# Equivariant graph message passing with gated, normalised node update

A Trainium2 kernel in raw Bass, and a series of changes to it. Each change is traced through the code, then its result is given.

A setup block builds the transformed node table `m.h`, prepares the weights and counts in `m.misses` whether the edge order fits the fast path; a miss selects a slower `Else` path. The fast path walks 782 quads of four 128-edge tiles in rounds of eight: gpsimd gathers source rows into a ring of 16 places in `rows`, and the tensor engine computes edge weights. The vector engine forms `prod` and `sel`, the tensor engine sums tiles and combines them into node windows, and the scalar engine copies these out and stores them in `m.agg`. SP loads finished node blocks two rounds behind and stores normalised blocks three rounds behind. Semaphores such as `rows_loaded[p]`, `prod_ready`, `tiles_summed` and `agg_stored` order the reuse of buffers between engines and DMAs.

## The inputs

The reference program's inputs, by name, type and shape:

~~~text
x: float32 [12500, 160]
src: int32 [400000]
dst: int32 [400000]
edge_attr_4: float32 [400000, 4]
edge_attr_64: float32 [400000, 64]
node_vec1: float32 [12500, 1]
L0_gnn_lin1_ws: float32 [64, 64]
L0_gnn_lin1_wv: float32 [32, 32]
L0_gnn_fc_w1: float32 [64, 64]
L0_gnn_fc_w2: float32 [64, 224]
L0_gnn_sc_ws: float32 [64, 96]
L0_gnn_sc_wv: float32 [32, 32]
L0_gnn_lin2_ws: float32 [96, 96]
L0_gnn_lin2_wv: float32 [128, 32]
~~~

## The kernel

This version passes the check below. Parts that the changes do not touch are left out, as marked.

~~~python
from contextlib import ExitStack
import numpy as np
import concourse.bass as bass
from concourse import mybir
F32 = mybir.dt.float32
I32 = mybir.dt.int32
ALU = mybir.AluOpType
ACT = mybir.ActivationFunctionType
AX = mybir.AxisListType
ds = bass.ds
P = 128
N, E = 12500, 400000
S, V, HID = 64, 32, 64
F = S + 3 * V
SO = S + V
WN = 2 * S + 3 * V
PW = 14 * V
K4 = 4
AW = F
TW = AW - P
EPS = 1e-5
TILES = 3128
EP = TILES * P
QT = 4
QUADS = TILES // QT
W = 32
W8 = 8
CHECKS = 15
RING = 8
ROUNDS = QUADS // RING
REST = QUADS - ROUNDS * RING
GROUP = 2
PRING = 4
PLACES = 2 * RING
LOOSE = 12 * RING
QE = QT * P
CH = QE // 2
E4_ROUNDS = 4
SRC_FIRST = 128
E4_FIRST = E4_ROUNDS * RING * QT
E4_PIECES = 8
E4_PIECE = (TILES - E4_FIRST) // E4_PIECES
assert E4_FIRST + E4_PIECES * E4_PIECE == TILES and REST % 2 == 0
NBLK = (N + P - 1) // P
REAL = -(-E // P)
LAST_REAL = REAL - (QUADS - 1) * QT
EARLY_QUAD = QUADS - 2
SPARE_FREE = QUADS - REST + 2
assert 0 < LAST_REAL <= QT and REST == 6 and ROUNDS == NBLK - 1
LASTN = N - (NBLK - 1) * P
CB = 4
SLOTS = 8
AGG_ROWS = 99 * P
SPARE = N + W
W_ORDER = [(64, 64), (192, 32), (160, 32), (128, 32), (0, 64)]
B5X, B4Z, B2A, B5Y, B2B, B4X, B5Z, B4Y, B3X, B1A = 0, 1, 2, 3, 4, 5, 6, 8, 9, 12
PICK = [(B3X, 1), (B2A, 1), (B5X, 2), (B5X, 1)]
LOW_AT = V * PICK[1][0]
LOW_STEP = V * (PICK[0][0] - PICK[1][0])
HIGH = V * (PICK[2][0] + 5 * PICK[2][1] - 1)
assert LOW_STEP >= AW and HIGH >= V * (PICK[3][0] + 5 * PICK[3][1])
CHUNKS = K4 * F // P
CHUNKED = NBLK // CB * CB
XW = F + 1
HCHUNKS = NBLK // CB
AHEAD = RING
XBEFORE = [9, 11, 13, 15, 17, 19, 21, 23]
WARM_UNITS = 6
UNITS = [unit for c in range(HCHUNKS + 1) for unit in [("h", c)] + [("x", j) for j in range(AHEAD) if XBEFORE[j] == c]]
assert len(XBEFORE) == AHEAD and len(UNITS) == HCHUNKS + 1 + AHEAD and AHEAD * QT <= SRC_FIRST
def unit_of(kind, c):
    return UNITS.index((kind, c))
def x_unit(n):
    return n < len(UNITS) and UNITS[n][0] == "x"
C_W = HID ** -0.5 * 16.0 ** -0.5
C_S = C_W * SO ** -0.5
C_V = C_W * P ** -0.5
# ... lines 78 to 108 left out
def setup_block(nc, io, m):
    with ExitStack() as ctx:
        def sb(name, shape, dt=F32):
            return ctx.enter_context(nc.sbuf_tensor(name, shape, dt))
        def sem(name):
            return ctx.enter_context(nc.semaphore(name))
# ... lines 115 to 157 left out
        psl = [ctx.enter_context(nc.psum_tensor(f"psl{i}", [P, 512], F32)) for i in range(2)]
        psr = [ctx.enter_context(nc.psum_tensor(f"psr{i}", [P, 512], F32)) for i in range(3)]
        psf = ctx.enter_context(nc.psum_tensor("psf", [P, 512], F32))
        pxt = ctx.enter_context(nc.psum_tensor("pxt", [P, 512], F32))
        pxz = ctx.enter_context(nc.psum_tensor("pxz", [P, 512], F32))
# ... lines 163 to 213 left out
        def _(sp):
            sp.dma_start(stage_s[:], io["lin1_ws"]).then_inc(s_lin1, 16)
            for i in range(K4):
                sp.dma_start(l1v[V * i:V * i + V, :], io["lin1_wv"]).then_inc(s_lin1, 16)
            def load_x(c, width):
                if c >= SLOTS:
                    sp.wait_ge(s_high, unit_of("h", c - SLOTS) + 1)
                    sp.sem_inc(s_tick, 1)
                sp.dma_start(xa[:, c % SLOTS, 0:width], io["xaT"][:, c * CB * P:c * CB * P + width]).then_inc(s_xin[c % SLOTS], 16)
                sp.dma_start(xz[:, c % SLOTS, :], io["xzT"][:, c * P:c * P + P]).then_inc(s_xin[c % SLOTS], 16)
            def load_dst(half):
                tiles = slice(TILES // 2 * half, TILES // 2 * half + TILES // 2)
                sp.dma_start(m.dst[:, tiles], io["dstT"][:, tiles]).then_inc(s_dst[half], 16)
                sp.dma_start(tbase[:, tiles], io["tile_base"][:, tiles].to_broadcast([P, TILES // 2])).then_inc(s_dst[half], 16)
            load_x(0, CB * P)
            sp.dma_start(a_rows[:], io["aP"]).then_inc(s_a, 16)
            sp.dma_start(m.a[:], io["aT"]).then_inc(s_a, 16)
            for c in range(1, HCHUNKS):
                load_x(c, CB * P)
                if c == 5:
                    load_dst(0)
                if c == 7:
                    load_dst(1)
                if c == 9:
                    for j in range(QT):
                        sp.dma_start(qbase[W * j:W * j + W, :], io["quad_base"][j:j + 1, :].to_broadcast([W, QUADS])).then_inc(s_bases, 16)
                    sp.dma_start(qfirst[:], io["quad_base"][0:1, :].to_broadcast([P, QUADS])).then_inc(s_bases, 16)
            load_x(HCHUNKS, rest)
            sp.dma_start(m.e4[:, 0:E4_FIRST, :], io["e4T"][:, 0:E4_FIRST, :]).then_inc(s_edge, 16)
            sp.wait_ge(s_fc, 1)
            sp.sem_inc(s_tick, 1)
            for dst, src in late:
                sp.dma_start(dst, src).then_inc(s_fcw, 16)
            sp.wait_ge(s_edge, 16)
            sp.wait_ge(s_fcw, n_fcw)
            sp.wait_ge(m.es_loaded, 16)
        @block.gpsimd
        def _(pool):
            nc.gpsimd.iota(iot[:], pattern=[[1, P]], base=0, channel_multiplier=-1).then_inc(s_iota, 1)
            nc.gpsimd.iota(iotp[:, 0, :], pattern=[[0, P // W8], [1, W8]], base=0, channel_multiplier=0).then_inc(s_iota, 1)
            nc.gpsimd.iota(iotp[:, 1, :], pattern=[[0, K4], [1, K4], [0, W8]], base=0, channel_multiplier=0).then_inc(s_iota, 1)
            nc.gpsimd.iota(iotk[:], pattern=[[1, K4]], base=0, channel_multiplier=0).then_inc(s_iota, 1)
            nc.gpsimd.iota(iotw[:], pattern=[[1, W]], base=0, channel_multiplier=0).then_inc(s_iota, 1)
            nc.gpsimd.iota(iotr[:], pattern=[[P, ROUNDS - 1]], base=P, channel_multiplier=0).then_inc(s_iota, 1)
            nc.gpsimd.iota(m.spare[:], pattern=[[1, 1]], base=SPARE, channel_multiplier=1).then_inc(s_iota, 1)
            for dst, src in loads:
                pool.dma_start(dst, src).then_inc(s_w, 16)
            pool.wait_ge(s_src, 16)
            for t in range(AHEAD * QT):
                nc.gpsimd.indirect_dma_start(
                    out=xg[:, t, :], out_offset=None, in_=io["xg"],
                    in_offset=bass.IndirectOffsetOnAxis(ap=m.src[:, t:t + 1], axis=0)).then_inc(s_xrow[t // QT], 16)
            for half in range(2):
                pool.wait_ge(s_dst[half], 32)
            nc.gpsimd.tensor_copy(m.base[:], m.dst[0:1, 0:TILES:QT])
        @block.vector
        def _(dve):
            step = [0]
            def then(ins):
                ins.then_inc(s_dve, 1)
                step[0] += 1
                dve.wait_ge(s_dve, step[0])
# ... lines 276 to 278 left out
            then(nc.vector.memset(lw1z[:], 0.0))
            dve.wait_ge(s_lin1, 80)
            nc.vector.tensor_scalar(lw1[0:S, 0:S], stage_s[:], S ** -0.5, None, ALU.mult)
            for i in range(2, K4):
                r = slice(V * i, V * i + V)
                nc.vector.tensor_scalar(lw1[r, r], l1v[r, :], V ** -0.5, None, ALU.mult)
            for i in range(K4):
                r = slice(V * i, V * i + V)
                last = nc.vector.tensor_scalar(lw1z[r, r], l1v[r, :], V ** -0.5, None, ALU.mult)
            last.then_inc(s_lw, 1)
            def high_part(n, kind, c):
                blocks = 2 if (kind, c) == ("h", HCHUNKS) else CB
# ... lines 291 to 302 left out
                nc.vector.tensor_tensor(out[:, :, P:F], psr[n % 3][:, 0:V * blocks].rearrange("p (b c) -> p b c", c=V),
                                        scale.to_broadcast([P, blocks, V]), ALU.mult).then_inc(s_highcp, 1)
            def identity():
                dve.wait_ge(s_iota, 7)
                then(nc.vector.tensor_copy(iotf[:], iot[:]))
                nc.vector.tensor_scalar(m.ident[:], iotf[:], 0.0, None, ALU.is_equal).then_inc(s_ident, 1)
                nc.vector.tensor_scalar(m.earlier[:], iotf[:], 0.0, None, ALU.is_lt)
                nc.vector.tensor_copy(m.win[:], iotw[:])
                nc.vector.tensor_copy(rowp[:], iotp[:]).then_inc(s_row, 1)
            def clear():
                nc.vector.memset(m.fc2[:], 0.0)
                nc.vector.memset(m.fc1[:], 0.0).then_inc(s_fc, 1)
                nc.vector.memset(m.w5[:], 0.0)
                then(nc.vector.memset(m.mscv[:], 0.0))
            def shift_pattern():
                dve.wait_ge(s_place, 1)
                then(nc.vector.tensor_copy(place[:, 0:2], psp))
                nc.vector.tensor_scalar(dist[:], m.win[:], place[:, 0:1], None, ALU.subtract)
                then(nc.vector.tensor_copy(far[:], iotk[:]))
                then(nc.vector.tensor_scalar(far[:], far[:], place[:, 1:2], 1e6, ALU.not_equal, ALU.mult))
                then(nc.vector.tensor_tensor(m.shift[:], dist[:].unsqueeze(1).to_broadcast([P, K4, W]),
                                             far[:].unsqueeze(2).to_broadcast([P, K4, W]), ALU.add))
                nc.vector.tensor_scalar(m.ahalf[:], m.a[:], 0.5, None, ALU.mult)
            def axis(t, r, i):
                return t[r, :].rearrange("p (d i) -> p d i", i=3)[:, :, i]
            def self_weights():
                dve.wait_ge(s_w, n_w)
                nc.vector.tensor_scalar(m.mscs[:], stage_sc[:], S ** -0.5, None, ALU.mult)
                for i in range(3):
                    r = slice(V * i, V * i + V)
                    nc.vector.tensor_scalar(axis(m.mscv, r, i), scv[r, :], V ** -0.5, None, ALU.mult)
            def lin2_weights(k):
                for n, (part, to, scale) in enumerate(lin2_rows()):
                    if n // 5 != k:
                        continue
                    r, chunk = slice(V * (n % 4), V * (n % 4) + V), m.w5[:, n // 4, :]
                    if to is None:
                        nc.vector.tensor_scalar(chunk[r, 0:SO], l2s[r, part, :], scale, None, ALU.mult)
                    else:
                        nc.vector.tensor_scalar(axis(chunk[:, SO:2 * SO], r, to), l2v[r, part, :], scale, None, ALU.mult)
            def quarter(k):
                return slice(TILES // 4 * k, TILES // 4 * k + TILES // 4)
            def local_nodes(k):
                dve.wait_ge(s_dst[k // 2], 32)
                then(nc.vector.tensor_tensor(m.local[:, quarter(k)], m.dst[:, quarter(k)], tbase[:, quarter(k)], ALU.subtract))
            def extreme(n, of, op):
                return nc.vector.tensor_reduce(ext[:, n:n + 1], of, AX.X, op)
            def window_starts():
                dve.wait_ge(s_bases, 16 * (QT + 1))
                nc.vector.tensor_tensor(m.off[:, 0, :], qbase[:], qfirst[:], ALU.subtract)
            def earlier_starts():
                nc.vector.memset(m.off[:, 1, 0:1], -1e6)
                nc.vector.tensor_tensor(m.off[:, 1, 1:QUADS], qbase[:, 0:QUADS - 1], qfirst[:, 1:QUADS], ALU.subtract)
            def window_steps():
                nc.vector.tensor_tensor(delta, qfirst[:, 1:QUADS], qfirst[:, 0:QUADS - 1], ALU.subtract)
                nc.vector.tensor_tensor(fence[:], tbase[:, (2 * RING + 1) * QT:TILES:RING * QT], iotr[:], ALU.subtract)
            def quad_reach():
                then(nc.vector.tensor_tensor(after, qbase[:, 0:QUADS - 2], qfirst[:, 2:QUADS], ALU.subtract))
            def orders():
                extreme(12, after, ALU.max)
                then(extreme(13, fence[:], ALU.min))
            def check(n, value, limit, op):
                return nc.vector.tensor_scalar(bad[:, n:n + 1], value, float(limit), None, op)
            def checks():
                limits = [(W8 - 1, 0)] * 4 + [(W - W8, 0), (W, 1), (-W8, 0)]
                for n, (most, least) in enumerate(limits):
                    check(2 * n, ext[:, 2 * n:2 * n + 1], most, ALU.is_gt)
                    check(2 * n + 1, ext[:, 2 * n + 1:2 * n + 2], least, ALU.is_lt)
                nc.vector.tensor_copy(place[:, 0:1], tbase[:, 0:1])
                nc.vector.tensor_copy(place[:, 2:3], tbase[:, EARLY_QUAD * QT:EARLY_QUAD * QT + 1])
                then(nc.vector.tensor_copy(place[:, 1:2], tbase[:, TILES - QT:TILES - QT + 1]))
                nc.vector.tensor_scalar(place[:, 0:1], place[:, 0:1], 0.0, None, ALU.is_gt)
                nc.vector.tensor_scalar(place[:, 2:3], place[:, 2:3], float((NBLK - 1) * P), None, ALU.is_lt)
                then(nc.vector.tensor_scalar(place[:, 1:2], place[:, 1:2], float(N - W), None, ALU.is_lt))
                nc.vector.tensor_reduce(bad[:, 14:15], place[:], AX.X, ALU.max).then_inc(s_bad, 1)
            def count_misses():
                dve.wait_ge(s_badn, 1)
                then(nc.vector.tensor_reduce(badn[:], psf[0:1, 0:CHECKS], AX.X, ALU.add))
                then(nc.vector.tensor_copy(m.misses[:], badn[:]))
            for n, (kind, c) in enumerate(UNITS):
# ... lines 383 to 393 left out
                if n == 0:
                    identity()
                if n == 1:
                    clear()
                if n == 3:
                    shift_pattern()
                if n == 6:
                    self_weights()
                    lin2_weights(0)
                if n == 7:
                    lin2_weights(1)
                    lin2_weights(2)
                if n == 8:
                    lin2_weights(3)
                    local_nodes(0)
                for k in range(4):
                    if k and n == 8 + 3 * k:
                        local_nodes(k)
                    if n == 9 + 3 * k:
                        extreme(2 * k, m.local[:, quarter(k)], ALU.max)
                    if n == 10 + 3 * k:
                        extreme(2 * k + 1, m.local[:, quarter(k)], ALU.min)
                if n == 20:
                    window_starts()
                if n == 21:
                    earlier_starts()
                if n == 22:
                    window_steps()
                if n == 23:
                    quad_reach()
                if n == 24:
                    extreme(8, m.off[:, 0, :], ALU.max)
                    extreme(9, m.off[:, 0, :], ALU.min)
                if n == 25:
                    extreme(10, delta, ALU.max)
                    extreme(11, delta, ALU.min)
                if n == 26:
                    orders()
                if n == 27:
                    checks()
                if n == len(UNITS) - 1:
                    count_misses()
        @block.tensor
        def _(pe):
            pe.wait_ge(s_ones, 1)
            def keep_warm(columns):
                nc.tensor.matmul(psf[:, 0:columns], ones[:], wide[:, 0:columns], start=True, stop=True)
# ... lines 441 to 443 left out
            def rows_of(n, b, width, left):
                out = psl[n % 2][0:width, P * b:P * b + P] if b < CB - 1 else psr[n % 3][0:width, P:2 * P]
                return nc.tensor.matmul(out, left[:, b * P:b * P + width], lw1[:], start=True, stop=True)
            def last_axis(n, blocks, last):
                r = slice(0, V * blocks)
                return nc.tensor.matmul(psr[n % 3][:, r], last[r, :], lw1z[r, r], start=True, stop=True)
# ... lines 450 to 457 left out
            for n, (kind, c) in enumerate(UNITS):
# ... lines 459 to 479 left out
                if blocks == CB:
                    rows_of(n, CB - 1, P, left)
                last_axis(n, blocks, last).then_inc(s_high, 1)
                if n == 2:
                    pe.wait_ge(s_row, 1)
                    for k in range(2):
                        ins = nc.tensor.matmul(psp[:, k:k + 1], rowp[:, k, :], ones[0:1, 0:1], start=True, stop=True)
                    ins.then_inc(s_place, 1)
                if n == len(UNITS) - 3:
                    pe.wait_ge(s_bad, 1)
                    nc.tensor.matmul(psf[0:1, 0:CHECKS], ones[:, 0:1], bad[:], start=True, stop=True).then_inc(s_badn, 1)
        @block.scalar
        def _(act):
            act.dma_start(m.src[:, 0:SRC_FIRST], io["srcT"][:, 0:SRC_FIRST]).then_inc(s_src, 16)
            act.dma_start(m.es[:], io["esP"][:, 0:2 * CH]).then_inc(m.es_loaded, 16)
            act.wait_ge(s_ones, 1)
            nc.scalar.activation(warm[:], ones[:, 0:1], ACT.Silu)
            act.wait_ge(s_a, 32)
            def low_half(n, kind, c):
                if kind == "h" and c >= SLOTS:
# ... lines 500 to 532 left out
def edge_block(nc, io, m):
    with ExitStack() as ctx:
        def sb(name, shape, dt=F32):
            return ctx.enter_context(nc.sbuf_tensor(name, shape, dt))
        def sem(name):
            return ctx.enter_context(nc.semaphore(name))
        es, es_loaded = m.es, m.es_loaded
        hid = sb("hid", [P, 2 * CH])
        idx = sb("idx", [P, 1], I32)
        rows, prod = m.rows, m.prod
        sel = sb("sel", [P, PRING, QT, K4, W8])
        tsum = sb("tsum", [P, 2, 512])
        shifts = sb("shifts", [P, PRING, 2, K4, W])
        aggsb = sb("aggsb", [P, 2, AW])
        ag = sb("nag", [P, K4 * AW])
        xin = sb("nxin", [P, F + 2 * P])
        turned = sb("turned", [P, CHUNKS, P])
# ... lines 550 to 564 left out
        psw = [ctx.enter_context(nc.psum_tensor(f"psw{b}", [P, QT, 256], F32)) for b in range(2)]
        psx = ctx.enter_context(nc.psum_tensor("psx", [P, 2 * CH], F32))
        pst = ctx.enter_context(nc.psum_tensor("pst_e", [P, 512], F32))
        psd = ctx.enter_context(nc.psum_tensor("psd", [P, 512], F32))
        psg = ctx.enter_context(nc.psum_tensor("psg", [P, 512], F32))
# ... lines 570 to 576 left out
        hid_summed = sem("hid_summed")
        hid_ready = sem("hid_ready")
        w_ready = sem("w_ready")
        loads_seen = sem("loads_seen")
        stores_seen = sem("stores_seen")
        rows_loaded = [sem(f"rows_loaded{p}") for p in range(PLACES)]
        pad_cleared = sem("pad_cleared")
        hot_ready = sem("hot_ready")
        prod_ready = sem("prod_ready")
        shifts_ready = sem("shifts_ready")
        tiles_summed = sem("tiles_summed")
        tsum_copied = sem("tsum_copied")
        quad_summed = sem("quad_summed")
# ... lines 590 to 633 left out
        def all_products(out, w, vec, n):
            weigh(out, w, vec, (B5X, B5Y, B5Z), S, range(0, 3), n)
            weigh(out, w, vec, (B4X, B4Y), S + V, range(0, 2), n)
            weigh(out, w, vec, (B4Z,), S + V, range(2, 3), n)
            weigh(out, w, vec, (B3X, B3X + 1, B3X + 2), S + 2 * V, range(0, 3), n)
            w2 = out[:, :, V * B2A:V * B2A + 2 * S].rearrange("p t (b s c) -> p t b s c", s=2, c=V)[:, :, :, 0, :]
            halves = "p t (b c) -> p t b c"
            nc.vector.tensor_tensor(w2, w[:, :, 0:S].rearrange(halves, c=V), vec[:, :, 0:S].rearrange(halves, c=V), ALU.mult)
            return nc.vector.tensor_tensor(out[:, :, V * B1A:V * B1A + S], w[:, :, S + 3 * V:WN], vec[:, :, 0:S], ALU.mult)
# ... lines 643 to 648 left out
        def input_bufs(o, sums, inputs, turned_sums):
            o.ag, o.xin, o.turned = sums, inputs, turned_sums
            o.xr, o.xs, o.xv = inputs[:, 0:F], inputs[0:S, F:F + P], inputs[0:3 * V, F + P:F + 2 * P]
            return o
        def psum_bufs(o, four, last, lin):
            o.four, o.last, o.lin = four, last, lin
            return o
# ... lines 656 to 661 left out
            def slots(x, z):
                return rows[:, 16 * v + x:16 * v + z, :].rearrange("p k f -> p (k f)")
# ... lines 664 to 671 left out
        def _(sp):
            miss = sp.value_load(m.misses[0:1, 0:1], min_val=0, max_val=CHECKS * P)
            def node_sums(k, width, bufs, c):
                nodes, r = ds(k * P, width), slice(0, width)
                sp.dma_start(bufs.ag[r, :], m.agg[nodes, :]).then_inc(n_in[c], 16)
            def node_inputs(k, width, bufs, c):
                nodes, r = ds(k * P, width), slice(0, width)
                sp.dma_start(bufs.xin, io["xN"][ds(k * P, P), :]).then_inc(n_in[c], 16)
            def node_load(k, width, bufs, c, free):
                if free:
                    sp.wait_ge(n_res, k)
                sp.sem_inc(loads_seen, 1)
                node_sums(k, width, bufs, c)
                node_inputs(k, width, bufs, c)
            def node_store(k, width, bufs):
                sp.wait_ge(n_norm, k + 1)
                sp.sem_inc(loads_seen, 1)
                sp.dma_start(io["out"][ds(k * P, width), :], bufs.yn[0:width, :]).then_inc(n_out, 16)
            def round_of(R, quads, loading, storing):
                if loading:
                    sp.wait_ge(agg_stored[0], 16 * ((RING // 2) * R + 1))
                    sp.sem_inc(loads_seen, 1)
                    node_load(R - 2, P, main, 0, storing)
                if quads < RING:
                    sp.wait_ge(prod_ready, SPARE_FREE)
                    sp.sem_inc(loads_seen, 1)
                    node_inputs(NBLK - 2, P, spare[0], 1)
                    node_inputs(NBLK - 1, LASTN, spare[1], 2)
                    sp.wait_ge(agg_stored[1], 16 * (EARLY_QUAD // 2))
                    sp.sem_inc(loads_seen, 1)
                    node_sums(NBLK - 2, P, spare[0], 1)
                if storing and quads == RING:
                    node_store(R - 3, P, main)
            def load_sources():
                sp.dma_start(m.src[:, SRC_FIRST:TILES], io["srcT"][:, SRC_FIRST:TILES]).then_inc(src_loaded, 16)
            with sp.If(miss == 0):
                load_sources()
                round_of(2, RING, True, False)
                with sp.Fori(3, ROUNDS) as R:
                    round_of(R, RING, True, True)
                round_of(ROUNDS, REST, True, True)
                for b in range(2):
                    sp.wait_ge(agg_stored[b], 16 * (QUADS // 2))
                sp.sem_inc(loads_seen, 1)
                node_sums(NBLK - 1, LASTN, spare[1], 2)
                node_store(ROUNDS - 3, P, main)
# ... lines 718 to 721 left out
            with sp.Else():
                load_sources()
                sp.wait_ge(g_zero, 1)
                with sp.Fori(0, AGG_ROWS // P) as b:
                    sp.dma_start(m.agg[ds(b * P, P), :], gsum[:]).then_inc(g_cleared, 16)
                sp.wait_ge(g_cleared, 16 * (AGG_ROWS // P))
                def tile(q, u, first):
                    if not first:
                        sp.wait_ge(g_added, 16 * (QT * q + u))
                        sp.sem_inc(loads_seen, 1)
                    h = S * (u % 2)
                    sp.dma_start(es[0:S, 0:P], io["esP"][h:h + S, ds(q * CH + P * (u // 2), P)]).then_inc(g_es, 16)
                    sp.dma_start(dstrow[:], io["dst"][ds(QT * q + u, 1), :].to_broadcast([P, P])).then_inc(g_dst, 16)
                for u in range(QT):
                    tile(0, u, u == 0)
                with sp.Fori(1, QUADS) as q:
                    for u in range(QT):
                        tile(q, u, False)
                sp.wait_ge(g_added, 16 * TILES)
                node_load(0, P, main, 0, False)
                with sp.Fori(1, NBLK - 1) as k:
# ... lines 743 to 749 left out
        def _(pool):
            miss = pool.value_load(m.misses[0:1, 0:1], min_val=0, max_val=CHECKS * P)
            for c in range(len(m.h_stored)):
                pool.wait_ge(m.h_stored[c], m.h_stores[c])
                pool.sem_inc(stores_seen, 1)
            def gather(q, j, summed):
                p = q % PLACES
                if summed:
                    pool.wait_ge(tiles_summed, summed)
                t = q * QT + j
                if t == SRC_FIRST:
                    pool.wait_ge(src_loaded, 16)
                nc.gpsimd.indirect_dma_start(
                    out=rows[:, p * QT + j, :], out_offset=None, in_=m.h,
                    in_offset=bass.IndirectOffsetOnAxis(ap=m.src[:, t:t + 1], axis=0)).then_inc(rows_loaded[p], 16)
            def freed(q):
                if q < 2 * PLACES:
                    return max(0, q - PLACES + 1)
                if q % GROUP:
                    return 0
                return q - PLACES + GROUP if q < LOOSE else q - 2
            with pool.If(miss == 0):
                for q in range(AHEAD, QUADS):
                    for j in range(QT if q < QUADS - 1 else LAST_REAL):
                        gather(q, j, freed(q) if j == 0 else 0)
            with pool.Else():
                with pool.Fori(0, TILES) as t:
                    pool.wait_ge(g_idx, t + 1)
                    pool.sem_inc(g_seen, 1)
                    nc.gpsimd.indirect_dma_start(
                        out=rows[:, 0, :], out_offset=None, in_=m.h,
                        in_offset=bass.IndirectOffsetOnAxis(ap=idx[:, 0:1], axis=0)).then_inc(g_rows, 16)
                    pool.wait_ge(g_copy, t + 1)
                    pool.sem_inc(g_seen, 1)
                    nc.gpsimd.indirect_dma_start(
                        out=m.agg, out_offset=bass.IndirectOffsetOnAxis(ap=row[:, 0:1], axis=0),
                        in_=gsum[:], in_offset=None, compute_op=ALU.add).then_inc(g_added, 16)
        @block.scalar
        def _(act):
            miss = act.value_load(m.misses[0:1, 0:1], min_val=0, max_val=CHECKS * P)
            def load(r):
                act.dma_start(es[:], io["esP"][:, ds(r * (2 * CH), 2 * CH)]).then_inc(es_loaded, 16)
            def load_edges(q):
                if q == 0:
# ... lines 794 to 796 left out
                tiles = slice(E4_FIRST + q * E4_PIECE, E4_FIRST + (q + 1) * E4_PIECE)
                act.dma_start(m.e4[:, tiles, :], io["e4T"][:, tiles, :]).then_inc(e4_loaded, 16)
            def activate(r, free, following):
                act.wait_ge(hid_summed, r + 1)
# ... lines 801 to 805 left out
            def copy_out(q, i, b, free):
                act.wait_ge(quad_summed, q + 1)
                if free:
                    act.wait_ge(agg_stored[b], 16 * i)
                for k in range(K4):
                    r = slice(W * k, W * k + W)
# ... lines 812 to 814 left out
            def load_bases(R, quads):
                act.load(bases[0:quads], m.base[0:1, ds(R * RING, quads)])
            def store(q, i, b, u, free):
# ... lines 818 to 820 left out
                if b:
                    act.wait_ge(agg_stored[0], 16 * (i + 1))
                elif free:
                    act.wait_ge(agg_stored[1], 16 * i)
                act.sem_inc(stores_seen, 1)
                act.dma_start(m.agg[ds(at, W), :].rearrange("n (k c) -> k n c", k=K4),
                              aggsb[:, b, :]).then_inc(agg_stored[b], 16)
            def copy_tiles(q, b):
                act.wait_ge(tiles_summed, q + 1)
                nc.scalar.activation(tsum[:, b, 0:PW], pst[:, 0:PW], ACT.Copy).then_inc(tsum_copied, 1)
            def node_copy(k, width, bufs):
                act.wait_ge(n_turned, 2 * k + 1)
                src = bufs.four.rearrange("p (c n) -> p c n", c=4)[:, :, 0:width]
                nc.scalar.activation(bufs.turned[:, 0:4, 0:width], src, ACT.Copy).then_inc(n_freed, 1)
            def node_copy_last(k, width, bufs):
                act.wait_ge(n_turned, 2 * k + 2)
                nc.scalar.activation(bufs.turned[:, 4, 0:width], bufs.last[:, 0:width], ACT.Copy).then_inc(n_freed, 1)
            def node_gates(k, width, bufs):
                r, col = slice(0, width), ds(k, 1)
# ... lines 840 to 842 left out
                nc.scalar.activation(bufs.tanh_g[r, :], bufs.lin[r, S:SO], ACT.Tanh, scale=m.ahalf[r, col])
                nc.scalar.activation(bufs.vec_s[r, :], bufs.lin[r, SO:2 * SO], ACT.Copy, scale=m.a[r, col]).then_inc(n_freed, 1)
            def node_std(k, width, bufs):
                act.wait_ge(n_var, k + 1)
                nc.scalar.activation(bufs.rstd[0:width, :], bufs.rstd[0:width, :], ACT.Sqrt).then_inc(n_std, 1)
            def round_of(R, quads, first, turning, gating, edges=False):
                rest = quads < RING
                for u in range(quads):
                    i, b = R * (RING // 2) + u // 2, u % 2
                    if b == 0 and not (rest and u == quads - 2):
                        activate(i + 1, True, not (rest and u == quads - 4))
                    if gating and u == 1:
                        node_gates(R - 3, P, main)
                    if turning and u == (3 if rest else 5):
                        node_copy(R - 2, P, main)
                    if turning and u == (4 if rest else 7):
                        node_copy_last(R - 2, P, main)
                    if u or not first:
                        copy_out(R * RING + u - 1, i - 1 + b, 1 - b, not first or u >= 3)
                    copy_tiles(R * RING + u, b)
                    if u or not first:
                        store(R * RING + u - 1, i - 1 + b, 1 - b, (u - 1) % RING, not first or u >= 3)
                    if rest and u == 5:
                        node_gates(R - 2, P, late)
                    if u == 0:
                        load_bases(R, quads)
                    if edges:
                        load_edges(u)
                    if gating and u == 6:
                        node_std(R - 3, P, main)
# ... lines 873 to 912 left out
        def _(dve):
            miss = dve.value_load(m.misses[0:1, 0:1], min_val=0, max_val=CHECKS * P)
            def window_hits(I, u):
                tiles = ds((I * RING + u) * QT, 2 * QT)
                nc.vector.tensor_tensor(
                    hot[:, u // 2 % 2, :, :], win.unsqueeze(1).to_broadcast([P, 2 * QT, W8]),
                    m.local[:, tiles].unsqueeze(2).to_broadcast([P, 2 * QT, W8]), ALU.is_equal).then_inc(hot_ready, 1)
            def products(I, u, tiles=QT):
                q = I * RING + u
# ... lines 922 to 928 left out
                nc.vector.tensor_tensor(
                    sel[:, q % PRING, :, :, :], hot[:, u // 2 % 2, QT * b:QT * b + QT, :].unsqueeze(2).to_broadcast([P, QT, K4, W8]),
                    m.e4[:, ds(q * QT, QT), :].unsqueeze(3).to_broadcast([P, QT, K4, W8]), ALU.mult)
                p = q % PLACES
                if tiles < QT:
                    nc.vector.memset(rows[:, QT * p + tiles:QT * p + QT, :], 0.0).then_inc(pad_cleared, 1)
                    dve.wait_ge(pad_cleared, 1)
                dve.wait_ge(w_ready, q + 1)
                if q >= AHEAD:
                    dve.wait_ge(rows_loaded[p], 16 * (QT * (q // PLACES - (p < AHEAD)) + tiles))
                vec = rows[:, QT * p:QT * p + QT, :]
                all_products(prod[:, q % PRING, :, :], psw[b], vec, QT).then_inc(prod_ready, 1)
                if q >= PRING:
                    dve.wait_ge(quad_summed, q - PRING + 1)
                nc.vector.tensor_tensor(
                    shifts[:, q % PRING, :, :, :].rearrange("p h k n -> p h (k n)"),
# ... lines 945 to 947 left out
            def node_residual(k, width, bufs, following):
# ... lines 949 to 951 left out
                if following:
                    dve.wait_ge(n_norm, k)
                nc.vector.tensor_scalar(bufs.gate[r, :], bufs.tanh_g[r, :], 0.5, 0.5, ALU.mult, ALU.add).then_inc(n_gate, 1)
                nc.vector.tensor_tensor(bufs.y[r, 0:S], bufs.act_s[r, :], bufs.xr[r, 0:S], ALU.add)
                dve.wait_ge(n_gate, k + 1)
                nc.vector.tensor_tensor(vec, bufs.vec_s[r, :].rearrange("p (d i) -> p d i", i=3),
                                        bufs.gate[r, :].unsqueeze(2).to_broadcast([width, V, 3]), ALU.mult).then_inc(n_mul, 1)
                dve.wait_ge(n_mul, k + 1)
                nc.vector.tensor_tensor(bufs.y[r, S:F], bufs.y[r, S:F], bufs.xr[r, S:F], ALU.add).then_inc(n_res, 1)
# ... lines 961 to 968 left out
            def node_variance(k, width, bufs):
                dve.wait_ge(n_aggr, k + 1)
                nc.vector.tensor_scalar(bufs.rstd[0:width, :], bufs.aggr[0:width, 1:2], EPS, None, ALU.add).then_inc(n_var, 1)
            def node_normalise(k, width, bufs, stored):
                r = slice(0, width)
# ... lines 974 to 978 left out
                dve.wait_ge(n_rstd, k + 1)
                nc.vector.tensor_scalar(bufs.yn[r, :], bufs.y[r, :], bufs.aggr[r, 0:1], bufs.rstd[r, :], ALU.subtract, ALU.mult).then_inc(n_norm, 1)
            def node_finish(k, width, bufs, following):
                node_residual(k, width, bufs, following)
# ... lines 983 to 985 left out
            def node_all(k, width, stored):
                node_finish(k, width, main, stored)
                node_normalise(k, width, main, stored)
            def round_of(R, quads, first, finishing, stored):
                for u in range(quads):
                    products(R, u, LAST_REAL if quads < RING and u == quads - 1 else QT)
                    if finishing and u == 2:
                        node_residual(R - 3, P, main, stored)
                    if finishing and u == 3:
                        node_stats(R - 3, P, main)
                    if finishing and u == 4:
                        node_moments(R - 3, P, main)
                    if finishing and u == 5:
                        node_variance(R - 3, P, main)
                    if finishing and u == 7:
                        node_normalise(R - 3, P, main, stored)
# ... lines 1002 to 1023 left out
            with dve.Else():
# ... lines 1025 to 1027 left out
                STEPS = 6
                with dve.Fori(0, TILES) as t:
                    step = [0]
                    def then(ins):
                        ins.then_inc(g_step, 1)
                        step[0] += 1
                        dve.wait_ge(g_step, t * STEPS + step[0])
                    dve.wait_ge(g_es, 16 * (t + 1))
                    dve.wait_ge(g_dst, 16 * (t + 1))
                    nc.vector.tensor_tensor(same[:], dstrow[:], m.dst[:, ds(t, 1)].to_broadcast([P, P]), ALU.is_equal).then_inc(g_step, 1)
                    step[0] += 1
                    nc.vector.tensor_copy(idx[:, 0:1], m.src[:, ds(t, 1)]).then_inc(g_idx, 1)
                    dve.wait_ge(g_step, t * STEPS + step[0])
                    then(nc.vector.tensor_tensor(before[:], same[:], m.earlier[:], ALU.mult))
# ... lines 1042 to 1056 left out
        def _(pe):
# ... lines 1058 to 1069 left out
            def sum_tiles(q):
                pe.wait_ge(prod_ready, q + 1)
                for j in range(QT):
                    ins = nc.tensor.matmul(pst[W * j:W * j + W, 0:PW], sel[:, q % PRING, j, :, :], prod[:, q % PRING, j, :],
# ... lines 1074 to 1095 left out
                nc.tensor.matmul(bufs.last[:, 0:width], bufs.ag[0:width, 4 * P:5 * P], m.ident[0:width, 0:width], start=True,
                                 stop=True, is_transpose=True, skip_group_check=True).then_inc(n_turned, 1)
            def node_lin(k, width, bufs):
                pe.wait_ge(n_freed, 3 * k + 2)
                both, outs, outv = (bufs.lin[0:width, x:y] for x, y in ((0, 2 * SO), (0, SO), (SO, 2 * SO)))
                steps = [(both, bufs.turned[:, n, 0:width], m.w5[:, n, :]) for n in range(CHUNKS)]
                steps += [(outs, bufs.xs[:, 0:width], m.mscs[:]), (outv, bufs.xv[:, 0:width], m.mscv[:])]
                for n, (out, left, right) in enumerate(steps):
                    ins = nc.tensor.matmul(out, left, right, start=(n == 0), stop=(n == len(steps) - 1), skip_group_check=True)
                ins.then_inc(n_lin, 1)
            def keep_warm(times):
                for n in range(times):
                    nc.tensor.matmul(pst[:, 0:256], m.ident[:], tsum[:, 0, 0:256], start=True, stop=True)
            def round_of(R, quads, first, turning, gating):
                rest = quads < RING
                for u in range(quads):
                    q, i, b = R * RING + u, R * (RING // 2) + u // 2, u % 2
                    if not (rest and u == quads - 1):
                        weights(i + b, 1 - b)
                    if b == 0 and not (rest and u == quads - 2):
                        if gating and u in (0, 2):
                            pe.wait_ge(n_freed, 3 * R - (6 if u else 7))
                        if turning and u == 6:
                            pe.wait_ge(n_freed, 3 * R - 5)
                        hidden(i + 1)
                    if gating and u == 1:
                        node_lin(R - 3, P, main)
                    if turning and u == (3 if rest else 5):
                        if rest:
                            pe.wait_ge(n_freed, 3 * R - 6)
                        node_turn(R - 2, P, main, 0, 32 * (R - 1))
                    if turning and u == (4 if rest else 7):
                        node_turn_last(R - 2, P, main)
                    if u or not first:
                        combine(q - 1, 1 - b, not first or u >= 2)
                    sum_tiles(q)
                    if rest and u == 5:
                        node_lin(R - 2, P, late)
# ... lines 1134 to 1175 left out
def build(nc, io):
    with ExitStack() as ctx:
        def sb(name, shape, dt=F32):
            return ctx.enter_context(nc.sbuf_tensor(name, shape, dt))
        m = Shared()
        m.h = nc.dram_tensor("h_table", (N, F), F32).ap()
        m.agg = nc.dram_tensor("agg_table", (AGG_ROWS, K4 * AW), F32).ap()
# ... lines 1183 to 1202 left out
        m.es_loaded = ctx.enter_context(nc.semaphore("es_loaded"))
        m.rows = sb("rows", [P, PLACES * QT, F])
        m.prod = sb("prod", [P, PRING, QT, PW])
        m.h_stored = [ctx.enter_context(nc.semaphore(f"h_stored{c}")) for c in range(SLOTS)]
# ... lines 1207 to 1209 left out
def kernel(x, src, dst, edge_attr_4, edge_attr_64, node_vec1, L0_gnn_lin1_ws, L0_gnn_lin1_wv, L0_gnn_fc_w1,
# ... lines 1211 to 1215 left out
    def padded(x, row):
        return np.concatenate([x, np.repeat(row, EP - E, axis=0)])
# ... lines 1218 to 1222 left out
    def strided(x):
        rows = x.shape[0]
        return np.concatenate([x[:, :whole].reshape(rows, whole // (CB * P), P, CB).transpose(0, 1, 3, 2).reshape(rows, whole), x[:, whole:]], axis=1)
# ... lines 1226 to 1229 left out
    xN = np.zeros((NBLK, P, F + 2 * P), xT.dtype)
    xN[:, :, 0:F] = np.concatenate([x, np.zeros((NBLK * P - N, F), x.dtype)]).reshape(NBLK, P, F)
    xN[:, 0:S, F:F + P], xN[:, 0:3 * V, F + P:] = xp[:, 0:S], xp[:, S:F]
    tile_base = dst.reshape(TILES, P)[:, 0]
    arrays = {
        "xg": np.concatenate([xT.T, np.asarray(node_vec1).reshape(N, 1)], axis=1),
        "quad_base": tile_base.reshape(QUADS, QT).T,
        "xN": xN.reshape(NBLK * P, F + 2 * P), "xaT": xq[0:P], "aT": a.reshape(NBLK, P).T, "aP": strided(a[:, :whole]).reshape(CHUNKED, P).T, "xzT": xz.reshape(V, chunks, CB, P).transpose(2, 0, 1, 3).reshape(CB * V, chunks * P),
        "srcT": src.reshape(TILES, P).T, "dstT": dst.reshape(TILES, P).T, "dst": dst.reshape(TILES, P),
        "tile_base": dst.reshape(TILES, P)[:, 0:1].T,
        "e4T": e4.reshape(TILES, P, K4).transpose(1, 0, 2),
        "esP": es.reshape(QUADS, 2, 2, P, S).transpose(2, 4, 0, 1, 3).reshape(2 * S, QUADS * CH),
        "lin1_ws": L0_gnn_lin1_ws, "lin1_wv": L0_gnn_lin1_wv, "fc_w1": L0_gnn_fc_w1,
        "fc_w2": L0_gnn_fc_w2, "sc_ws": L0_gnn_sc_ws, "sc_wv": L0_gnn_sc_wv, "lin2_ws": L0_gnn_lin2_ws,
# ... lines 1244 to 1247 left out
    for name, a in arrays.items():
        a = np.ascontiguousarray(a)
        launch[f"in_{name}"] = a
        io[name] = nc.dram_tensor(f"in_{name}", a.shape, mybir.dt.from_np(a.dtype), kind="ExternalInput").ap()
    io["out"] = nc.dram_tensor("out", (N, F), F32, kind="ExternalOutput").ap()
# ... lines 1253 to 1255 left out
~~~

## The check

Each version is built for the chip and then run in the instruction-level simulator with its race detector on. The run must end, and the outputs must be finite and agree with the reference within bounds. A version can fail by a data race (a PSUM bank conflict among them), a semaphore race, a deadlock, NaN or inf, wrong values, a read of memory that it has not written, or a refusal by the build. The simulator fills memory that was never written with NaN and refuses most reads of bytes that still belong to an earlier tile.

## Change 1, to the kernel above

~~~diff
--- before.py
+++ after.py
@@ -32,6 +32,19 @@
 GROUP = 2
 PRING = 4
 PLACES = 2 * RING
+AHEAD = RING
+TRIP = 3
+TRIPS = (ROUNDS - 3) // (2 * TRIP)
+def fetched_quad(k):
+    return RING * (TRIP * k + 7) + RING - 1
+FETCHED = [fetched_quad(k) for k in range(2 * TRIPS)]
+def gathered(q):
+    if q < AHEAD:
+        return 0
+    return LAST_REAL if q == QUADS - 1 else QT - (q in FETCHED)
+BATCH = 8
+FETCH_ROWS = [(0, 24, 40), (40, 64, 88), (88, 112, P)]
+assert FETCHED[-1] < ROUNDS * RING and 2 * TRIP * RING % PLACES == 0
 LOOSE = 12 * RING
 QE = QT * P
 CH = QE // 2
@@ -63,7 +76,6 @@
 CHUNKED = NBLK // CB * CB
 XW = F + 1
 HCHUNKS = NBLK // CB
-AHEAD = RING
 XBEFORE = [9, 11, 13, 15, 17, 19, 21, 23]
 WARM_UNITS = 6
 UNITS = [unit for c in range(HCHUNKS + 1) for unit in [("h", c)] + [("x", j) for j in range(AHEAD) if XBEFORE[j] == c]]
@@ -540,6 +552,8 @@
         hid = sb("hid", [P, 2 * CH])
         idx = sb("idx", [P, 1], I32)
         rows, prod = m.rows, m.prod
+        fetched = [sb(f"fetched{b}", [P, F]) for b in range(2)]
+        fidx = sb("fetch_indices", [1, P], I32)
         sel = sb("sel", [P, PRING, QT, K4, W8])
         tsum = sb("tsum", [P, 2, 512])
         shifts = sb("shifts", [P, PRING, 2, K4, W])
@@ -580,6 +594,9 @@
         loads_seen = sem("loads_seen")
         stores_seen = sem("stores_seen")
         rows_loaded = [sem(f"rows_loaded{p}") for p in range(PLACES)]
+        fetch_idx = sem("fetch_indices_loaded")
+        handed = [sem(f"handed_over{b}") for b in range(2)]
+        fetch_rows = [sem(f"fetched_rows{b}") for b in range(2)]
         pad_cleared = sem("pad_cleared")
         hot_ready = sem("hot_ready")
         prod_ready = sem("prod_ready")
@@ -702,12 +719,53 @@
                     node_sums(NBLK - 2, P, spare[0], 1)
                 if storing and quads == RING:
                     node_store(R - 3, P, main)
+            def node_begin(R, loading, storing):
+                if loading:
+                    sp.wait_ge(agg_stored[0], 16 * ((RING // 2) * R + 1))
+                    sp.sem_inc(loads_seen, 1)
+                    node_load(R - 2, P, main, 0, storing)
+            places = [sp.alloc_register(f"source{n}") for n in range(BATCH)]
+            def fetch_indices(k, first):
+                if not first:
+                    sp.wait_ge(prod_ready, fetched_quad(k - 2) + 1)
+                    sp.sem_inc(loads_seen, 1)
+                sp.dma_start(fidx[:], io["srcR"][ds(fetched_quad(k) * QT + QT - 1, 1), :]).then_inc(fetch_idx, 16)
+                sp.wait_ge(fetch_idx, 16 * (k + 1))
+                sp.sem_inc(loads_seen, 1)
+            def fetch(b, first, last):
+                for at in range(first, last, BATCH):
+                    sp.load(places, fidx[0:1, at:at + BATCH])
+                    for n in range(BATCH):
+                        node = sp.snap(places[n], min_val=0, max_val=N - 1)
+                        sp.dma_start(fetched[b][at + n:at + n + 1, :], m.h[ds(node, 1), :]).then_inc(fetch_rows[b], 16)
+            def hand_over(k, b, trip):
+                p = FETCHED[b] % PLACES
+                sp.wait_ge(fetch_rows[b], 16 * P * (trip + 1))
+                sp.sem_inc(loads_seen, 1)
+                sp.wait_ge(prod_ready, fetched_quad(k) - PLACES + 1)
+                sp.sem_inc(loads_seen, 1)
+                sp.dma_start(rows[:, QT * p + QT - 1, :], fetched[b][:]).then_inc(handed[b], 16)
+            def trip_of(trip, first):
+                for b in range(2):
+                    k = 2 * trip + b
+                    for r in range(TRIP):
+                        R = 3 + TRIP * k + r
+                        node_begin(R, True, True)
+                        if r == 0:
+                            fetch_indices(k, first)
+                        fetch(b, FETCH_ROWS[r][0], FETCH_ROWS[r][1])
+                        node_store(R - 3, P, main)
+                        fetch(b, FETCH_ROWS[r][1], FETCH_ROWS[r][2])
+                    hand_over(k, b, trip)
             def load_sources():
                 sp.dma_start(m.src[:, SRC_FIRST:TILES], io["srcT"][:, SRC_FIRST:TILES]).then_inc(src_loaded, 16)
             with sp.If(miss == 0):
                 load_sources()
                 round_of(2, RING, True, False)
-                with sp.Fori(3, ROUNDS) as R:
+                trip_of(0, True)
+                with sp.Fori(1, TRIPS) as trip:
+                    trip_of(trip, False)
+                with sp.Fori(3 + 2 * TRIP * TRIPS, ROUNDS) as R:
                     round_of(R, RING, True, True)
                 round_of(ROUNDS, REST, True, True)
                 for b in range(2):
@@ -770,7 +828,7 @@
                 return q - PLACES + GROUP if q < LOOSE else q - 2
             with pool.If(miss == 0):
                 for q in range(AHEAD, QUADS):
-                    for j in range(QT if q < QUADS - 1 else LAST_REAL):
+                    for j in range(gathered(q)):
                         gather(q, j, freed(q) if j == 0 else 0)
             with pool.Else():
                 with pool.Fori(0, TILES) as t:
@@ -935,7 +993,9 @@
                     dve.wait_ge(pad_cleared, 1)
                 dve.wait_ge(w_ready, q + 1)
                 if q >= AHEAD:
-                    dve.wait_ge(rows_loaded[p], 16 * (QT * (q // PLACES - (p < AHEAD)) + tiles))
+                    dve.wait_ge(rows_loaded[p], 16 * sum(gathered(n) for n in range(p, q + 1, PLACES)))
+                if q in FETCHED:
+                    dve.wait_ge(handed[FETCHED.index(q) % 2], 16 * (FETCHED.index(q) // 2 + 1))
                 vec = rows[:, QT * p:QT * p + QT, :]
                 all_products(prod[:, q % PRING, :, :], psw[b], vec, QT).then_inc(prod_ready, 1)
                 if q >= PRING:
@@ -1233,6 +1293,7 @@
     tile_base = dst.reshape(TILES, P)[:, 0]
     arrays = {
         "xg": np.concatenate([xT.T, np.asarray(node_vec1).reshape(N, 1)], axis=1),
+        "srcR": src.reshape(TILES, P),
         "quad_base": tile_base.reshape(QUADS, QT).T,
         "xN": xN.reshape(NBLK * P, F + 2 * P), "xaT": xq[0:P], "aT": a.reshape(NBLK, P).T, "aP": strided(a[:, :whole]).reshape(CHUNKED, P).T, "xzT": xz.reshape(V, chunks, CB, P).transpose(2, 0, 1, 3).reshape(CB * V, chunks * P),
         "srcT": src.reshape(TILES, P).T, "dstT": dst.reshape(TILES, P).T, "dst": dst.reshape(TILES, P),
~~~

The last tile's gather for each quad in `FETCHED` moves from the gpsimd queue to per-row SP loads into `fetched[b]`, which `hand_over` copies into `rows`. Two things are to be checked: whether `fidx` and `fetched[b]` are rewritten only after their earlier contents have been read, and whether the `prod_ready`, `handed` and `rows_loaded` waits order that copy after the slot's old readers and before `all_products`.

`hand_over` waits on `fetch_rows[b]` for `16 * P * (trip + 1)`, which is all 128 row loads of that trip, and each load took its address from a register filled by `sp.load(places, ...)`. The next `fetch_indices` stands after that wait, so every read of `fidx` is over before it is rewritten. `fetched[b]` comes into use again two fetches later, behind `sp.wait_ge(prod_ready, fetched_quad(k - 2) + 1)`. Those products had waited on `handed[b]`, so the old copy has left the buffer; the first trip has no older contents.

The fetched quads are 63, 87, up to 759, alternating between places 15 and 7. For quad 63, `hand_over` waits for `prod_ready` 48: quad 47, the last user of place 15, has been gathered and read. Gpsimd gathers tiles 0 to 2 only, so `rows_loaded[15]` reaches 16 * (4 + 4 + 4 + 3) = 240, exactly the vector threshold. The wait for 16 on `handed[0]` covers tile 3. SP issues that copy after round 5, and quads 48 to 62 wait on no `handed`, so it can be reached; the later fetches repeat this every 24 quads. SP's reads of `m.h` stand behind the `agg_stored[0]` wait of round 3, which rests on gathers that gpsimd issued after its `h_stored` waits.

Verdict: it passes the check.

Result: the version passed the check.

## Change 2, to the kernel above

~~~diff
--- before.py
+++ after.py
@@ -397,39 +397,35 @@
                     clear()
                 if n == 3:
                     shift_pattern()
-                if n == 6:
+                if n == 4:
                     self_weights()
                     lin2_weights(0)
-                if n == 7:
-                    lin2_weights(1)
-                    lin2_weights(2)
-                if n == 8:
-                    lin2_weights(3)
-                    local_nodes(0)
+                if 5 <= n < 8:
+                    lin2_weights(n - 4)
                 for k in range(4):
-                    if k and n == 8 + 3 * k:
+                    if n == 9 + 3 * k:
                         local_nodes(k)
-                    if n == 9 + 3 * k:
+                    if n == 10 + 3 * k:
                         extreme(2 * k, m.local[:, quarter(k)], ALU.max)
-                    if n == 10 + 3 * k:
+                    if n == 11 + 3 * k:
                         extreme(2 * k + 1, m.local[:, quarter(k)], ALU.min)
-                if n == 20:
+                if n == 21:
                     window_starts()
-                if n == 21:
+                if n == 22:
                     earlier_starts()
-                if n == 22:
+                if n == 23:
                     window_steps()
-                if n == 23:
+                if n == 24:
                     quad_reach()
-                if n == 24:
+                if n == 25:
                     extreme(8, m.off[:, 0, :], ALU.max)
                     extreme(9, m.off[:, 0, :], ALU.min)
-                if n == 25:
+                if n == 26:
                     extreme(10, delta, ALU.max)
                     extreme(11, delta, ALU.min)
-                if n == 26:
+                if n == 27:
                     orders()
-                if n == 27:
+                if n == 28:
                     checks()
                 if n == len(UNITS) - 1:
                     count_misses()
@@ -490,6 +486,9 @@
                     nc.tensor.matmul(psf[0:1, 0:CHECKS], ones[:, 0:1], bad[:], start=True, stop=True).then_inc(s_badn, 1)
         @block.scalar
         def _(act):
+            act.dma_start(stage_s[:], io["lin1_ws"]).then_inc(s_lin1, 16)
+            for i in range(K4):
+                act.dma_start(l1v[V * i:V * i + V, :], io["lin1_wv"]).then_inc(s_lin1, 16)
             act.dma_start(m.src[:, 0:SRC_FIRST], io["srcT"][:, 0:SRC_FIRST]).then_inc(s_src, 16)
             act.dma_start(m.es[:], io["esP"][:, 0:2 * CH]).then_inc(m.es_loaded, 16)
             act.wait_ge(s_ones, 1)
@@ -540,6 +539,8 @@
         hid = sb("hid", [P, 2 * CH])
         idx = sb("idx", [P, 1], I32)
         rows, prod = m.rows, m.prod
+        fetched = [sb(f"fetched{b}", [P, F]) for b in range(2)]
+        fidx = sb("fetch_indices", [1, P], I32)
         sel = sb("sel", [P, PRING, QT, K4, W8])
         tsum = sb("tsum", [P, 2, 512])
         shifts = sb("shifts", [P, PRING, 2, K4, W])
~~~

The weight and check steps move to other units, the scalar queue gains loads of `stage_s` and `l1v` counted on `s_lin1`, and `fetched` and `fidx` are allocated. Two things are to be checked: whether every write to `stage_s` and `l1v` has landed when `s_lin1` passes 80 and `lw1` and `lw1z` are built, and whether `checks` still raises `s_bad` before the tensor engine needs `bad`.

SP's stream still opens with `sp.dma_start(stage_s[:], io["lin1_ws"]).then_inc(s_lin1, 16)` and four loads of `l1v`: five DMAs, 80 counts. The scalar stream now opens with the same five, so `s_lin1` can reach 160. No wait stands ahead of either set. The Trainium skill, page "DMA: Bandwidth & Descriptors", gives a waited completion semaphore as the only order between two DMAs. The scalar queue's write of `stage_s` is therefore unordered against SP's write of the same rows, which is a data race.

The threshold is a second fault. Two loads of `stage_s` and three of `l1v` also make 80, so `dve.wait_ge(s_lin1, 80)` can pass with one slice of `l1v` missing, and a chip could build `lw1z` from unwritten rows. The two writes clash first, since each heads its stream, while that read waits for five loads.

`checks` moves to n = 28. `UNITS` has 25 + 8 = 33 entries, and the tensor engine asks for `s_bad` at n = 30, so that place holds. The failure is at `stage_s`.

Verdict: it fails with a data race.

Result: the version failed with a data race.

~~~text
RaceCondition: Single-core race (core 0)
WRITE(stage_s) without proper synchronization with prior op WRITE(stage_s) that updates lin1_loaded to 16, but this WRITE only waited on lin1_loaded >= 0. Both are SDMA packets (numbered per (queue, engine) ring, over the whole run, in the order their producers registered them): prior is packets on HWDGE queue of SP (qSPDynamicHW) engines 0,1,2,3,4,5,6,7,8,9,10,11,12,13,14,15 (#0 on engine 0); current is packets on HWDGE queue of Activation (qActDynamicHW) engines 0,1,2,3,4,5,6,7,8,9,10,11,12,13,14,15 (#0 on engine 0): different DMA queues, and nothing but a waited semaphore orders packets acr [cut]
[cut]
~~~

## Change 3, to the kernel above

~~~diff
--- before.py
+++ after.py
@@ -230,11 +230,11 @@
             sp.dma_start(m.a[:], io["aT"]).then_inc(s_a, 16)
             for c in range(1, HCHUNKS):
                 load_x(c, CB * P)
-                if c == 5:
+                if c == 7:
                     load_dst(0)
-                if c == 7:
+                if c == 10:
                     load_dst(1)
-                if c == 9:
+                if c == 12:
                     for j in range(QT):
                         sp.dma_start(qbase[W * j:W * j + W, :], io["quad_base"][j:j + 1, :].to_broadcast([W, QUADS])).then_inc(s_bases, 16)
                     sp.dma_start(qfirst[:], io["quad_base"][0:1, :].to_broadcast([P, QUADS])).then_inc(s_bases, 16)
@@ -313,6 +313,7 @@
                 nc.vector.memset(m.fc2[:], 0.0)
                 nc.vector.memset(m.fc1[:], 0.0).then_inc(s_fc, 1)
                 nc.vector.memset(m.w5[:], 0.0)
+                nc.vector.memset(m.mscs[:], 0.0)
                 then(nc.vector.memset(m.mscv[:], 0.0))
             def shift_pattern():
                 dve.wait_ge(s_place, 1)
@@ -327,7 +328,7 @@
                 return t[r, :].rearrange("p (d i) -> p d i", i=3)[:, :, i]
             def self_weights():
                 dve.wait_ge(s_w, n_w)
-                nc.vector.tensor_scalar(m.mscs[:], stage_sc[:], S ** -0.5, None, ALU.mult)
+                nc.vector.tensor_scalar(m.mscs[:, 0:SO], stage_sc[:], S ** -0.5, None, ALU.mult)
                 for i in range(3):
                     r = slice(V * i, V * i + V)
                     nc.vector.tensor_scalar(axis(m.mscv, r, i), scv[r, :], V ** -0.5, None, ALU.mult)
~~~

The `load_dst` and `qbase`/`qfirst` loads are issued after later `load_x` calls, `clear` also zeroes `m.mscs`, and `self_weights` writes `m.mscs[:, 0:SO]`. Two things are to be checked: whether the `s_high` waits ahead of the moved loads can be met without the vector steps that wait on `s_dst` and `s_bases`, and whether the `m.mscs` memset is ordered before the scaled write, which fills every column `node_lin` reads.

`load_x` waits on `s_high` only from c = 8, so `load_dst(0)`, issued after c = 7, has no such wait ahead of it. `load_dst(1)`, after c = 10, follows a wait for `unit_of("h", 2) + 1` = 3; the base loads, after c = 12, follow one for `unit_of("h", 4) + 1` = 5. The tensor engine raises `s_high` once per unit, so units 0 to 4 are enough. The vector engine waits on `s_dst[0]` from n = 8, on `s_dst[1]` from n = 14 and on `s_bases` at n = 20. Its named steps before n = 8 wait on `s_iota`, `s_place` and `s_w`. No circle closes.

The new memset precedes `then(nc.vector.memset(m.mscv[:], 0.0))`, whose completion the vector engine awaits at n = 1. Vector instructions are strict FIFO (the Trainium skill, "PSUM — Partial Sum Buffer"), so the zeros are in place before `self_weights` at n = 6. `node_lin` pairs `m.mscs[:]` with `outs`, columns 0 to `SO` = 96, so `m.mscs[:, 0:SO]` covers everything read, and no zero survives.

Verdict: it passes the check.

Result: the version passed the check.

## Change 4, on top of change 1

This one passes the check and is taken as given; later changes start from it.

~~~diff
--- before.py
+++ after.py
@@ -705,10 +705,7 @@
                 sp.sem_inc(loads_seen, 1)
                 sp.dma_start(io["out"][ds(k * P, width), :], bufs.yn[0:width, :]).then_inc(n_out, 16)
             def round_of(R, quads, loading, storing):
-                if loading:
-                    sp.wait_ge(agg_stored[0], 16 * ((RING // 2) * R + 1))
-                    sp.sem_inc(loads_seen, 1)
-                    node_load(R - 2, P, main, 0, storing)
+                node_begin(R, loading, storing)
                 if quads < RING:
                     sp.wait_ge(prod_ready, SPARE_FREE)
                     sp.sem_inc(loads_seen, 1)
~~~

## Change 5, on top of change 4

~~~diff
--- before.py
+++ after.py
@@ -759,10 +759,7 @@
             with sp.If(miss == 0):
                 load_sources()
                 round_of(2, RING, True, False)
-                trip_of(0, True)
-                with sp.Fori(1, TRIPS) as trip:
-                    trip_of(trip, False)
-                with sp.Fori(3 + 2 * TRIP * TRIPS, ROUNDS) as R:
+                with sp.Fori(3, ROUNDS) as R:
                     round_of(R, RING, True, True)
                 round_of(ROUNDS, REST, True, True)
                 for b in range(2):
~~~

SP's calls to `trip_of` are removed, and one loop of `round_of` runs from round 3 to `ROUNDS`. Two things are to be checked: whether the loop issues each round's node load and store in the order the other engines' semaphores expect, and whether each vector wait on `handed`, with the last tile of each quad in `FETCHED`, still has a producer.

`round_of(R, RING, True, True)` issues `node_begin` and then `node_store(R - 3, P, main)`, the same pair that `trip_of` issued around its fetches. Rounds 3 to 96 each get one load and one store in order, so the first place holds.

`hand_over` holds the only `.then_inc(handed[b], 16)`, and only `trip_of` calls it. Nothing now calls `trip_of`, so `handed[0]` stays at 0. At quad 63, the last of round 7, `q in FETCHED` makes the vector engine wait for 16 on it, ahead of `all_products`.

`prod_ready` stops at 63. The tensor engine's `sum_tiles(63)` waits for 64, so `tiles_summed` stops at 63 too. The scalar engine's `copy_tiles(63, ...)` waits for 64 there, as does the gather of quad 78, where `freed` gives 78 - 16 + 2. SP waits in `node_store(4, ...)` for `n_norm` 5, which `node_normalise` raises only after quad 63's products. Every engine is parked. Tile 3 of quad 63 also has no writer, since `gathered(63)` is 3, but the vector engine stops before it would read that stale slot.

Verdict: it deadlocks.

Result: the version deadlocked.

~~~text
DeadlockException: Deadlock detected!
simulate(): machine quiescent with 37 timeline(s) still parked — deadlock:
  core 0 I-12523: parked on SemWait { wait: SyncWait { sync_type: semaphore, id: 186, ant_name: Some("tiles_summed"), wait_mode: sem_ge_imm, wait_value: Some(64), wait_reg: None }, receive_overhead_ns: 8 }
  core 0 I-12525: parked on DeviceAcquire { device: Engine { engine: Activation, component: WAIT_STAGE }, role: OTHER, parts: DeviceParts { mask: 65535, mode: 0 } }
  core 0 I-1280: parked on SemWait { wait: SyncWait { sync_type: semaphore, id: 206, ant_name: Some("n_norm"), wait_mode: sem_ge_reg, wait_value: None, wait_reg: Some("SP_tmp_1263") }, receive_overhead_ns: 0 }
[cut]
~~~
